# A change to a kernel

A Trainium2 kernel in Tile. Each change is traced through the code before it is run; then its result is given, and at the end why.

## The inputs

The reference program's inputs, by name, type and shape:

~~~text
x: float32 [4, 512, 512]
ctx_512: float32 [4, 512, 128]
g_xattn: float32 [2]
g_ffn: float32 [2]
L0_xattn_Wq: float32 [128, 128]
L0_xattn_Wk: float32 [128, 128]
L0_xattn_gamma_raw: float32 []
L0_ffn_w_gate: float32 [2048, 512]
L0_ffn_w_up: float32 [2048, 512]
L0_ffn_w_down: float32 [512, 2048]
L1_xattn_Wq: float32 [2048, 512]
L1_xattn_w_kc_q: float32 [16, 128, 384]
L1_xattn_w_kc_kv: float32 [16, 128, 128]
L1_xattn_W_qr: float32 [16, 384, 64]
L1_xattn_W_kr: float32 [16, 128, 64]
L1_xattn_Wo: float32 [512, 2048]
L1_ffn_w_norm: float32 [512]
L1_ffn_w_gv: float32 [4096, 512]
L1_ffn_w_out: float32 [512, 2048]
~~~

## The kernel

This version passes the check below.

~~~python
import math
from contextlib import ExitStack
import concourse.bass as bass
import concourse.tile as tile
from concourse import mybir
from concourse.masks import make_identity
from concourse._compat import with_exitstack
F32 = mybir.dt.float32
BF = mybir.dt.bfloat16
AF = mybir.ActivationFunctionType
ALU = mybir.AluOpType
AX = mybir.AxisListType
P = 128
B, S, D = 4, 512, 512
NT = S // P
NC = D // P
FF = 2048
NF = FF // P
DC = 128
NH = 16
DQ = 384
TOPK = max(1, int(S * 0.3))
SIM_SCALE = 1.0 / (math.sqrt(32.0) * 4.0)
EPS = 1e-5
MAGIC = 12582912.0
GONE = -3.0e38
F8 = mybir.dt.float8e4
@with_exitstack
def flamingo_kernel(
    ctx: ExitStack,
    tc: tile.TileContext,
    x, cx, cxT, g_x, g_f, gamma_raw,
    wq0T, wk0T, gateT, upT, downT,
    wqh, wkcq, wkckv, wqr, wkr, woT,
    w_norm, gvT, outT,
    had, cosq, sinq, cosk, sink,
    out,
):
    nc = tc.nc
    const = ctx.enter_context(tc.tile_pool(name="const", bufs=1))
    small = ctx.enter_context(tc.tile_pool(name="small", bufs=4))
    xp = ctx.enter_context(tc.tile_pool(name="xp", bufs=8))
    dram = ctx.enter_context(tc.tile_pool(name="dram", bufs=1, space=bass.MemoryType.DRAM))
    bp = ctx.enter_context(tc.tile_pool(name="bg", bufs=1))
    hp = ctx.enter_context(tc.tile_pool(name="heads", bufs=2))
    wp = ctx.enter_context(tc.tile_pool(name="attn", bufs=2))
    ps = ctx.enter_context(tc.tile_pool(name="ps", bufs=4, space=bass.MemoryType.PSUM))
    pst = ctx.enter_context(tc.tile_pool(name="pst", bufs=2, space=bass.MemoryType.PSUM))
    psb = ctx.enter_context(tc.tile_pool(name="psb", bufs=2, space=bass.MemoryType.PSUM))
    def mm_ps(name):
        return ps.tile([P, 512], F32, tag="mm", name=name)
    def tr_ps(name):
        return pst.tile([P, 4, P], F32, tag="tr", name=name)
    alone = [True]
    turn_of = {"tr": 0, "big": 0, "front": 0}
    def mine(kind, every):
        turn_of[kind] += 1
        return not alone[0] or turn_of[kind] % every == 0
    def bg_ps(name):
        return psb.tile([P, 512], F32, tag="bg", name=name)
    def gate_ps(name):
        return mm_ps(name) if alone[0] else bg_ps(name)
    def bg_tr(name, dt=F32):
        if mine("tr", 4):
            return psb.tile([P, 4, P], dt, tag="bg", name=name)
        return pst.tile([P, 4, P], dt, tag="tr", name=name)
    def two_k(tag, bufs, name):
        return bp.tile([P, 512], F32, tag=tag, name=name, bufs=bufs)
    def front_t(name):
        if mine("front", 2):
            return two_k("front", 3, name)
        return wp.tile([P, 512], F32, tag="pp", name=name, bufs=7)
    def gate_t(name):
        if alone[0]:
            return wp.tile([P, 512], F32, tag="ro", name=name, bufs=7)
        return two_k("gate", 2, name)
    def back_t(name):
        return two_k("back", 2, name)
    def big(name):
        turn_of["big"] += 1
        if not alone[0] or turn_of["big"] % 5 in (1, 3, 0):
            return bp.tile([P, FF], F32, tag="big", name=name, bufs=3)
        t = wp.tile([P, NT, S], F32, tag="pT", name=name)
        return t.rearrange("p j s -> p (j s)")
    ident = const.tile([P, P], F32, tag="ident", name="ident")
    make_identity(nc, ident)
    identb = const.tile([P, P], BF, tag="identb", name="identb")
    nc.vector.tensor_copy(identb, ident)
    ones = const.tile([P, P], F32, tag="ones", name="ones")
    nc.vector.memset(ones, 1.0)
    magic = const.tile([P, 2], F32, tag="magic", name="magic")
    nc.vector.memset(magic[:, 0:1], MAGIC)
    nc.vector.memset(magic[:, 1:2], -MAGIC)
    had_sb = const.tile([P, P], F32, tag="had", name="had_sb")
    nc.scalar.dma_start(had_sb, had)
    wqk = const.tile([P, 2, DC], F32, tag="wqk", name="wqk")
    nc.scalar.dma_start(wqk[:, 0, :], wq0T)
    nc.scalar.dma_start(wqk[:, 1, :], wk0T)
    cos_q = const.tile([P, 3, S], F32, tag="cosq", name="cos_q")
    sin_q = const.tile([P, 3, S], F32, tag="sinq", name="sin_q")
    gx_raw = const.tile([P, 5], F32, tag="graw", name="gx_raw")
    nc.scalar.dma_start(gx_raw[:, 0:2], g_x.partition_broadcast(P))
    nc.scalar.dma_start(gx_raw[:, 2:4], g_f.partition_broadcast(P))
    nc.scalar.dma_start(gx_raw[:, 4:5], gamma_raw.partition_broadcast(P))
    gt = const.tile([P, 4], F32, tag="gt", name="gt")
    nc.scalar.activation(gt, gx_raw[:, 0:4], AF.Tanh)
    tgx0, tgx1, tgf0, tgf1 = (gt[:, i : i + 1] for i in range(4))
    gam = const.tile([P, 1], F32, tag="gam", name="gam")
    nc.scalar.activation(gam, gx_raw[:, 4:5], AF.Sigmoid)
    c_keep = const.tile([P, 1], F32, tag="ck", name="c_keep")
    nc.vector.tensor_scalar(c_keep, gam, -1.0, 1.0, ALU.mult, ALU.add)
    nc.vector.tensor_tensor(c_keep, c_keep, tgx0, ALU.mult)
    c_new = const.tile([P, 1], F32, tag="cn", name="c_new")
    nc.vector.tensor_scalar(c_new, gam, 0.5, tgx0, ALU.mult, ALU.mult)
    def drain(gen):
        try:
            while True:
                next(gen)
        except StopIteration as e:
            return e.value
    def rsqrt_cols(v, n, name):
        w = small.tile([P, n], F32, tag="rs_w", name=f"w_{name}")
        r = small.tile([P, n], F32, tag="rs_r", name=f"r_{name}")
        t = small.tile([P, n], F32, tag="rs_t", name=f"t_{name}")
        nc.vector.tensor_scalar(w, v, EPS, None, ALU.add)
        nc.scalar.activation(t, w, AF.Sqrt)
        nc.vector.reciprocal(r, t)
        nc.vector.tensor_tensor(t, r, r, ALU.mult)
        nc.vector.tensor_tensor(t, t, w, ALU.mult)
        nc.vector.tensor_scalar(t, t, -0.5, 1.5, ALU.mult, ALU.add)
        nc.vector.tensor_tensor(r, r, t, ALU.mult)
        return r
    def ln_stats(tiles, name):
        k = len(tiles)
        st = small.tile([P, k, 6], F32, tag=f"ln_st{k}", name=f"st_{name}")
        mv = small.tile([P, k, 2], F32, tag=f"ln_mv{k}", name=f"mv_{name}")
        for j, t in enumerate(tiles):
            nc.vector.bn_stats(st[:, j, :], t)
            nc.vector.bn_aggr(mv[:, j, :], st[:, j, :])
        return mv, rsqrt_cols(mv[:, :, 1], k, name)
    def ln_tile(dst, src, j, mv, r):
        nc.vector.tensor_scalar(
            dst, src, mv[:, j, 0:1], r[:, j : j + 1], ALU.subtract, ALU.mult
        )
    def scales(amax, mul, name):
        m = small.tile([P, 1], F32, tag="as_m", name=f"m_{name}")
        nc.vector.tensor_scalar(m, amax, mul, EPS, ALU.mult, ALU.max)
        sc = small.tile([P, 1], F32, tag="as_s", name=f"s_{name}")
        nc.vector.reciprocal(sc, m)
        nc.vector.tensor_scalar(sc, sc, 127.0, mul, ALU.mult, ALU.mult)
        return m, sc
    def turned(src, dst, n, name):
        for k in range(n):
            pt = bg_tr(f"ptq_{name}_{k}", BF)
            for c in range(4):
                nc.tensor.transpose(pt[:, c, :], src[:, (4 * k + c) * P : (4 * k + c + 1) * P], identb)
            nc.scalar.copy(dst[:, 4 * k : 4 * k + 4, :], pt)
    def unmagic(dst, src):
        if alone[0]:
            nc.scalar.activation(dst, src, AF.Identity, bias=magic[:, 1:2])
        else:
            nc.vector.tensor_scalar(dst, src, MAGIC, None, ALU.subtract)
    marks = {}
    def ternary(specs, names, hold):
        found = []
        def piece(src, inner, i, name):
            t = big(f"{name}{i}")
            marks["load"] = nc.sync.dma_start(
                t if inner == 1 else t.rearrange("p (c o) -> p c o", c=inner), src(i)
            )
            return t
        for (src, inner, n, dst, count), name in zip(specs, names):
            acc = small.tile([P, n], F32, tag=f"wacc{n}", name=f"acc_{name}")
            held = []
            for i in range(n):
                t = piece(src, inner, i, f"sa_{name}")
                held.append(t)
                junk = bp.tile([P, FF], BF, tag="q", name=f"ja_{name}{i}") if hold else t
                nc.scalar.activation(junk, t, AF.Abs, accum_out=acc[:, i : i + 1])
                yield 4.0
            tot = small.tile([P, 1], F32, tag="wtot", name=f"tot_{name}")
            nc.vector.tensor_reduce(tot, acc, AX.X, ALU.add)
            pt = bg_ps(f"pt_{name}")
            marks["sum"] = nc.tensor.matmul(pt[:, 0:1], ones, tot, start=True, stop=True)
            sc = const.tile([P, 1], F32, tag=f"ws_{name}", name=f"ws_{name}")
            nc.vector.tensor_scalar(sc, pt[:, 0:1], 1.0 / count, EPS, ALU.mult, ALU.max)
            inv = const.tile([P, 1], F32, tag=f"wi_{name}", name=f"wi_{name}")
            nc.vector.reciprocal(inv, sc)
            found.append(sc)
            for i in range(n):
                t = held[i] if hold else piece(src, inner, i, f"sb_{name}")
                nc.scalar.activation(t, t, AF.Identity, scale=inv, bias=magic[:, 0:1])
                marks["sign"] = nc.scalar.activation(
                    dst(i), t, AF.Sign, bias=magic[:, 1:2], saturate=False
                )
                yield 4.0
        return found
    def feed_weights(first, name):
        wa = bp.tile([P, NC, 2 * FF], F8, tag="wa", name=f"wa_{name}")
        wd = bp.tile([P, NF, D], F8, tag="wd", name=f"wd_{name}")
        down = (downT if first else outT).rearrange("(t c p) o -> t p c o", p=P, c=4)
        last = (
            lambda i: down[i], 4, NF // 4,
            lambda i: wd[:, 4 * i : 4 * i + 4, :].rearrange("p c o -> p (c o)"), FF * D,
        )
        if first:
            rows = lambda w: (lambda i: w[i * P : (i + 1) * P, :])
            specs = [
                (rows(gateT), 1, NC, lambda i: wa[:, i, FF:], FF * D),
                (rows(upT), 1, NC, lambda i: wa[:, i, :FF], FF * D),
                last,
            ]
            sg, su, sd = yield from ternary(specs, [f"{name}g", f"{name}u", f"{name}d"], True)
        else:
            part = lambda i: slice((i % 2) * FF, (i % 2 + 1) * FF)
            specs = [
                (
                    lambda i: gvT[(i // 2) * P : (i // 2 + 1) * P, part(i)], 1, 2 * NC,
                    lambda i: wa[:, i // 2, part(i)], 2 * FF * D,
                ),
                last,
            ]
            sg, sd = yield from ternary(specs, [f"{name}v", f"{name}d"], False)
            su = sg
        gd = const.tile([P, 1], F32, tag=f"gd_{name}", name=f"gd_{name}")
        nc.vector.tensor_tensor(gd, sd, tgf0 if first else tgf1, ALU.mult)
        return wa, wd, sg, su, gd
    def woven(*gens):
        live = list(gens)
        while live:
            for gen in list(live):
                try:
                    yield next(gen)
                except StopIteration:
                    live.remove(gen)
    def gated(u, zq, wa, dg, y):
        for o in range(4):
            pg = gate_ps(f"pg_{u}_{o}")
            pu = gate_ps(f"pu_{u}_{o}")
            for pw, at in ((pg, FF + o * 512), (pu, o * 512)):
                for c in range(NC):
                    nc.tensor.matmul(
                        pw, zq[:, c, :], wa[:, c, at : at + 512],
                        start=(c == 0), stop=(c == NC - 1),
                    )
            sg = gate_t(f"sg_{u}_{o}")
            nc.scalar.activation(sg, pg, AF.Silu, scale=dg)
            nc.vector.tensor_tensor(y[:, o * 512 : (o + 1) * 512], sg, pu, ALU.mult)
            yield 0.9
    reached = []
    def tiles(name, ready, wa, back, spread):
        def gate(j):
            zq, dg, du = ready[j]
            y = big(f"ya_{name}_{j}")
            return gated(f"{name}_{j}", zq, wa, dg, y), back(j, y, du)
        def go(gen, parts):
            for _ in range(parts):
                next(gen, None)
        if not alone[0]:
            last = iter(())
            for j in range(NT):
                if j == 2:
                    reached.append(name)
                front, behind = gate(j)
                yield from woven(front, last)
                last = behind
            yield from last
            return
        front, cur = gate(0)
        drain(front)
        last = None
        for j in range(NT):
            front, after = gate(j + 1) if j + 1 < NT else (iter(()), None)
            for k in range(8 if spread else 4):
                if spread:
                    go(cur, 1)
                if k % 2 == 0 or not spread:
                    go(front, 1)
                yield 0.0
            if spread:
                if last:
                    go(last, 4)
                go(cur, 4)
            else:
                go(cur, 4)
            if last:
                drain(last)
            last, cur = cur, after
        drain(last)
        yield 0.0
    def projected(u, z, mul, wd, gd, last):
        parts = 4 if alone[0] and last else 1
        amax = small.tile([P, 1], F32, tag="amax", name=f"amaxh_{u}")
        width = FF // parts
        part = lambda t, k: t[:, k * width : (k + 1) * width]
        if parts > 1:
            am = small.tile([P, parts], F32, tag="amp", name=f"amp_{u}", bufs=1)
            for k in range(parts):
                nc.vector.tensor_reduce(
                    am[:, k : k + 1], part(z, k), AX.X, ALU.max, apply_absolute_value=True
                )
            nc.vector.tensor_reduce(amax, am, AX.X, ALU.max)
        else:
            nc.vector.tensor_reduce(amax, z, AX.X, ALU.max, apply_absolute_value=True)
        yield 2.3
        m, sc = scales(amax, mul, f"h{u}")
        q = bp.tile([P, FF], BF, tag="q", name=f"q_{u}")
        if parts == 1:
            nc.vector.tensor_scalar(z, z, sc, MAGIC, ALU.mult, ALU.add)
            yield 1.9
            unmagic(q, z)
            yield 1.3
        else:
            for k in range(parts):
                nc.vector.tensor_scalar(part(z, k), part(z, k), sc, MAGIC, ALU.mult, ALU.add)
                unmagic(part(q, k), part(z, k))
            yield 1.6
            yield 1.6
        zT = bp.tile([P, NF, P], BF, tag="zT", name=f"zT_{u}")
        turned(q, zT, 4, f"h{u}")
        col = small.tile([P, 1], F32, tag="cols", name=f"col_{u}")
        nc.vector.tensor_scalar(col, m, 1.0 / 127.0, gd, ALU.mult, ALU.mult)
        yield 0.4
        pd = bg_ps(f"pd_{u}")
        for c in range(NF):
            nc.tensor.matmul(
                pd, zT[:, c, :], wd[:, c, :], start=(c == 0), stop=(c == NF - 1)
            )
        return pd, col
    xs = {}
    FILL = 800
    def adjacency(b):
        cT = front_t(f"cT_{b}")
        nc.sync.dma_start(cT, cxT[:, b * S : (b + 1) * S])
        proj = []
        for i in range(2):
            pq = bg_ps(f"pq_{b}_{i}")
            nc.tensor.matmul(pq, wqk[:, i, :], cT, start=True, stop=True)
            t = bp.tile([P, S], F32, tag=f"qk{i}", name=f"qk{i}_{b}")
            nc.scalar.copy(t, pq)
            proj.append(t)
        qT, kT = proj
        if alone[0]:
            adj = hp.tile([P, NT, S], F32, tag="hT", name=f"adj_{b}", bufs=1)
        else:
            adj = big(f"adj_{b}").rearrange("p (j s) -> p j s", j=NT)
        rounds = (TOPK + 7) // 8
        at = (TOPK - 1) % 8
        for two in range(0, NT, 2):
            if two == (0 if alone[0] else NT - 2):
                for k in range(NT):
                    t = xp.tile([P, D], F32, tag="x", name=f"x{b}_{k}")
                    nc.sync.dma_start(t, x[(b * NT + k) * P : (b * NT + k + 1) * P, :])
                    xs[b, k] = t
            pair = range(two, two + 2)
            sims, works, m8 = {}, {}, {}
            for j in pair:
                i = f"{b}_{j}"
                psim = bg_ps(f"psim_{i}")
                nc.tensor.matmul(psim, qT[:, j * P : (j + 1) * P], kT, start=True, stop=True)
                sims[j] = gate_t(f"sim_{i}")
                nc.scalar.activation(sims[j], psim, AF.Copy, scale=SIM_SCALE)
                works[j] = back_t(f"work_{i}")
            cur = dict(sims)
            for r in range(rounds):
                with tc.high_priority(offset=-FILL):
                    for j in pair:
                        m8[j] = small.tile([P, 8], F32, tag="m8", name=f"m8_{b}_{j}_{r}")
                        nc.vector.max(m8[j], cur[j])
                yield 1.3
                with tc.high_priority(offset=-FILL):
                    if r < rounds - 1:
                        for j in pair:
                            nc.vector.match_replace(works[j], m8[j], cur[j], GONE)
                            cur[j] = works[j]
                yield 1.4
            for j in pair:
                sg = front_t(f"sig_{b}_{j}")
                nc.scalar.activation(sg, sims[j], AF.Sigmoid)
                nc.vector.scalar_tensor_tensor(
                    adj[:, j, :], sims[j], m8[j][:, at : at + 1], sg, ALU.is_ge, ALU.mult
                )
        mv, r = ln_stats([xs[b, j] for j in range(NT)], f"a{b}")
        kr = small.tile([P, NT], F32, tag="ckr", name=f"ckr_{b}")
        nc.vector.tensor_scalar(kr, r, c_keep, None, ALU.mult)
        km = small.tile([P, NT], F32, tag="ckm", name=f"ckm_{b}")
        nc.vector.scalar_tensor_tensor(km, mv[:, :, 0], -1.0, kr, ALU.mult, ALU.mult)
        nc.vector.tensor_scalar(kr, kr, 1.0, None, ALU.add)
        yield 5.0
        for j in range(NT):
            i = f"{b}_{j}"
            pt = gate_ps(f"padj_{i}").rearrange("p (k q) -> p k q", k=NT)
            for k in range(NT):
                nc.tensor.transpose(pt[:, k, :], adj[:, k, j * P : (j + 1) * P], ident)
            if alone[0]:
                nc.scalar.activation(
                    xs[b, j], xs[b, j], AF.Identity, bias=km[:, j : j + 1], scale=kr[:, j : j + 1]
                )
            else:
                nc.vector.tensor_scalar(
                    xs[b, j], xs[b, j], kr[:, j : j + 1], km[:, j : j + 1], ALU.mult, ALU.add
                )
            sym = front_t(f"sym_{i}")
            nc.vector.tensor_tensor(sym, adj[:, j, :], pt.rearrange("p k q -> p (k q)"), ALU.add)
            nc.vector.scalar_tensor_tensor(
                xs[b, j], sym, c_new, xs[b, j], ALU.mult, ALU.add
            )
            yield 2.0
    def butterfly(src, dst, pat, parts):
        s4 = src.rearrange(pat, t=2, **parts)
        d4 = dst.rearrange(pat, t=2, **parts)
        return (
            (d4[:, :, 0, :], s4[:, :, 0, :], s4[:, :, 1, :], ALU.add),
            (d4[:, :, 1, :], s4[:, :, 0, :], s4[:, :, 1, :], ALU.subtract),
        )
    def feed0(b, w):
        wa, wd, s_gate, s_up, gd = w
        quick = alone[0]
        if not quick:
            mv, r = ln_stats([xs[b, j] for j in range(NT)], f"f{b}")
            yield 4.5
        ready = []
        for j in range(NT):
            u = f"f{b}_{j}"
            n = front_t(f"n_{u}")
            h = front_t(f"h_{u}")
            if quick:
                mv, r = ln_stats([xs[b, j]], f"f{b}_{j}")
                ln_tile(n, xs[b, j], 0, mv, r)
            else:
                ln_tile(n, xs[b, j], j, mv, r)
            for src, dst, g in ((n, h, 2), (h, n, 1)):
                for args in butterfly(src, dst, "p (g t q) -> p g t q", {"g": g}):
                    (nc.vector if quick else nc.gpsimd).tensor_tensor(*args)
            pt = bg_tr(f"pn_{u}")
            for c in range(NC):
                nc.tensor.transpose(pt[:, c, :], n[:, c * P : (c + 1) * P], ident)
            hT_ = front_t(f"hT_{u}")
            nc.scalar.copy(hT_, pt.rearrange("p c q -> p (c q)"))
            pz = bg_ps(f"pza_{u}")
            for c in range(NC):
                cols = slice(c * P, (c + 1) * P)
                nc.tensor.matmul(pz[:, cols], hT_[:, cols], had_sb, start=True, stop=True)
            amax = small.tile([P, 1], F32, tag="amax", name=f"amaxa_{u}")
            nc.vector.tensor_reduce(amax, pz, AX.X, ALU.max, apply_absolute_value=True)
            yield 1.2
            m, sc = scales(amax, 1.0 / math.sqrt(D), f"a{u}")
            dg = small.tile([P, 1], F32, tag="dg", name=f"dg_{u}", bufs=6)
            nc.vector.tensor_scalar(dg, m, 1.0 / 127.0, s_gate, ALU.mult, ALU.mult)
            du = small.tile([P, 1], F32, tag="du", name=f"du_{u}", bufs=6)
            nc.vector.tensor_scalar(du, m, 1.0 / 127.0, s_up, ALU.mult, ALU.mult)
            nc.vector.tensor_scalar(h, pz, sc, MAGIC, ALU.mult, ALU.add)
            q = bp.tile([P, D], BF, tag="qa", name=f"qa_{u}")
            unmagic(q, h)
            zq = bp.tile([P, NC, P], BF, tag="zq", name=f"zq_{u}", bufs=4)
            turned(q, zq, 1, f"a{u}")
            ready.append((zq, dg, du))
            yield 2.0
        def back(j, ya, du):
            u = f"f{b}_{j}"
            yb = big(f"yb_{u}")
            for src, dst, g in ((ya, yb, 8), (yb, ya, 4), (ya, yb, 2), (yb, ya, 1)):
                for args in butterfly(src, dst, "p (g t q) -> p g t q", {"g": g}):
                    nc.vector.tensor_tensor(*args)
                    yield 1.3
            for k in range(4):
                pt = bg_tr(f"ph_{u}_{k}")
                for c in range(4):
                    at = (4 * k + c) * P
                    nc.tensor.transpose(pt[:, c, :], ya[:, at : at + P], ident)
                hT_ = back_t(f"yT_{u}_{k}")
                nc.scalar.copy(hT_, pt.rearrange("p c q -> p (c q)"))
                pz = bg_ps(f"pzh_{u}_{k}")
                for c in range(4):
                    cols = slice(c * P, (c + 1) * P)
                    nc.tensor.matmul(pz[:, cols], hT_[:, cols], had_sb, start=True, stop=True)
                nc.scalar.activation(
                    yb[:, k * 512 : (k + 1) * 512], pz, AF.Copy, scale=1.0 / math.sqrt(FF)
                )
                yield 0.3
            pd, col = yield from projected(u, yb, du, wd, gd, j == NT - 1)
            nc.vector.scalar_tensor_tensor(xs[b, j], pd, col, xs[b, j], ALU.mult, ALU.add)
            yield 0.8
        yield from tiles(f"f{b}", ready, wa, back, True)
    def feed1(b, w, wn):
        wa, wd, s_gv, _, gd = w
        xr = []
        for j in range(NT):
            if (b, j) in spilled:
                t = xp.tile([P, D], F32, tag="x", name=f"xr{b}_{j}")
                nc.sync.dma_start(t, spilled[b, j])
            else:
                t = xs[b, j]
            xr.append(t)
        mv, r = ln_stats(xr, f"g{b}")
        v = small.tile([P, NT], F32, tag="rms_v", name=f"rv_{b}")
        nc.vector.tensor_tensor(v, r, r, ALU.mult)
        nc.vector.tensor_tensor(v, v, mv[:, :, 1], ALU.mult)
        rr = rsqrt_cols(v, NT, f"rms{b}")
        quick = alone[0]
        if quick:
            cols = small.tile([P, 4, NT], F32, tag="g_cols", name=f"gc_{b}", bufs=1)
            ca, cc, ka, kc = (cols[:, k, :] for k in range(4))
            nc.vector.tensor_tensor(ca, r, rr, ALU.mult)
            nc.vector.scalar_tensor_tensor(cc, mv[:, :, 0], -1.0, ca, ALU.mult, ALU.mult)
        yield 5.5
        ready = []
        for j in range(NT):
            u = f"g{b}_{j}"
            n = front_t(f"n_{u}")
            if quick:
                nc.scalar.activation(
                    n, xr[j], AF.Identity, bias=cc[:, j : j + 1], scale=ca[:, j : j + 1]
                )
                nc.vector.tensor_tensor(n, n, wn, ALU.mult)
            else:
                ln_tile(n, xr[j], j, mv, r)
                nc.vector.scalar_tensor_tensor(xr[j], n, tgf1, xr[j], ALU.mult, ALU.add)
                nc.vector.scalar_tensor_tensor(n, n, rr[:, j : j + 1], wn, ALU.mult, ALU.mult)
            amax = small.tile([P, 1], F32, tag="amax", name=f"amaxg_{u}")
            nc.vector.tensor_reduce(amax, n, AX.X, ALU.max, apply_absolute_value=True)
            yield 2.7
            m, sc = scales(amax, 1.0, f"g{u}")
            du = small.tile([P, 1], F32, tag="du", name=f"du_{u}", bufs=6)
            nc.vector.tensor_scalar(du, m, 1.0 / 127.0, s_gv, ALU.mult, ALU.mult)
            nc.vector.tensor_scalar(n, n, sc, MAGIC, ALU.mult, ALU.add)
            q = bp.tile([P, D], BF, tag="qa", name=f"qa_{u}")
            unmagic(q, n)
            zq = bp.tile([P, NC, P], BF, tag="zq", name=f"zq_{u}", bufs=4)
            turned(q, zq, 1, f"g{u}")
            ready.append((zq, du, du))
            yield 1.8
        if quick:
            nc.vector.tensor_scalar(ka, r, tgf1, None, ALU.mult)
            nc.vector.tensor_tensor(kc, ka, mv[:, :, 0], ALU.mult)
            nc.vector.tensor_scalar(ka, ka, 1.0, None, ALU.add)
        def back(j, y, du):
            u = f"g{b}_{j}"
            if quick:
                nc.vector.tensor_scalar(
                    xr[j], xr[j], ka[:, j : j + 1], kc[:, j : j + 1], ALU.mult, ALU.subtract
                )
            pd, col = yield from projected(u, y, du, wd, gd, j == NT - 1)
            res = back_t(f"res_{u}")
            nc.vector.scalar_tensor_tensor(res, pd, col, xr[j], ALU.mult, ALU.add)
            i = b * NT + j
            nc.sync.dma_start(out[i * P : (i + 1) * P, :], res)
            yield 0.8
        yield from tiles(f"g{b}", ready, wa, back, False)
    NG = NH // 2
    kv, hT = {}, {}
    om_d, kr_d = {}, {}
    spilled = {}
    def ahead():
        cos_k = wp.tile([P, NT, DC], F32, tag="rs", name="cos_k", bufs=3)
        nc.gpsimd.dma_start(cos_k, cosk)
        sin_k = wp.tile([P, NT, DC], F32, tag="rs", name="sin_k", bufs=3)
        nc.gpsimd.dma_start(sin_k, sink)
        kvT = []
        hf = DC // 2
        for b in range(B):
            cb = wp.tile([P, NT, DC], F32, tag="qh", name=f"cb_{b}")
            nc.gpsimd.dma_start(cb, cx[b * S : (b + 1) * S, :].rearrange("(j p) d -> p j d", p=P))
            t = const.tile([P, NT, DC], F32, tag=f"kv{b}", name=f"kv_{b}")
            nc.gpsimd.tensor_tensor(t, cb, cos_k, ALU.mult)
            rt = wp.tile([P, NT, DC], F32, tag="rs", name=f"rt_{b}", bufs=3)
            nc.gpsimd.tensor_tensor(rt[:, :, :hf], cb[:, :, hf:], sin_k[:, :, :hf], ALU.mult)
            nc.gpsimd.tensor_tensor(rt[:, :, hf:], cb[:, :, :hf], sin_k[:, :, hf:], ALU.mult)
            nc.gpsimd.tensor_tensor(t, t, rt, ALU.add)
            kv[b] = t
        yield
        for h in range(NH):
            wv = hp.tile([P, DC], F32, tag="wk", name=f"wv_{h}", bufs=3)
            nc.sync.dma_start(wv, wkckv[h])
            wo = wp.tile([P, D], F32, tag="rs", name=f"wo_{h}", bufs=3)
            nc.sync.dma_start(wo, woT[h])
            po = mm_ps(f"pO_{h}")
            nc.tensor.matmul(po, wv, wo, start=True, stop=True)
            om = wp.tile([P, D], F32, tag="cxo", name=f"oms_{h}", bufs=3)
            nc.scalar.copy(om, po)
            d = dram.tile([P, D], F32, tag=f"om{h}", name=f"omd_{h}")
            nc.gpsimd.dma_start(d, om)
            om_d[h] = d
            yield
        for b in range(B):
            pt = tr_ps(f"pkv_{b}")
            for j in range(NT):
                nc.tensor.transpose(pt[:, j, :], kv[b][:, j, :], ident)
            tT = two_k("gate", 2, f"kvT_{b}") if b < 2 else hp.tile([P, S], F32, tag="om", name=f"kvT_{b}")
            nc.scalar.copy(tT, pt.rearrange("p j q -> p (j q)"))
            kvT.append(tT)
            yield
        for g in range(NG):
            wk = hp.tile([P, P], F32, tag="wk", name=f"wk_{g}", bufs=3)
            nc.sync.dma_start(wk, wkr[g])
            for b in range(B):
                pk = mm_ps(f"pk_{b}_{g}")
                nc.tensor.matmul(pk, wk, kvT[b], start=True, stop=True)
                k = wp.tile([P, S], F32, tag="cxo", name=f"krs_{b}_{g}", bufs=3)
                nc.scalar.copy(k, pk)
                d = dram.tile([P, S], F32, tag=f"kr{b}_{g}", name=f"krd_{b}_{g}")
                nc.gpsimd.dma_start(d, k)
                kr_d[b, g] = d
                yield
    def hidden_T(b):
        mv, r = ln_stats([xs[b, j] for j in range(NT)], f"q{b}")
        t = hp.tile([P, NC, S], F32, tag="hT", name=f"hT_{b}", bufs=1)
        for j in range(NT):
            n = wp.tile([P, D], F32, tag="pp", name=f"nq_{b}_{j}", bufs=7)
            ln_tile(n, xs[b, j], j, mv, r)
            pt = tr_ps(f"phT_{b}_{j}")
            for c in range(NC):
                nc.tensor.transpose(pt[:, c, :], n[:, c * P : (c + 1) * P], ident)
            nc.scalar.copy(t[:, :, j * P : (j + 1) * P], pt)
        hT[b] = t
    def query_weights(b, g):
        u = f"{b}_{g}"
        wqs = []
        for i in range(2):
            wq = hp.tile([P, NC, P], F32, tag="wq", name=f"wq_{u}_{i}")
            nc.sync.dma_start(wq, wqh[2 * g + i])
            wqs.append(wq)
        wc = hp.tile([P, 6 * P], F32, tag="wc", name=f"wc_{u}", bufs=1)
        nc.sync.dma_start(wc, wkcq[g])
        wr = hp.tile([P, 3 * P], F32, tag="wr", name=f"wr_{u}", bufs=1)
        nc.sync.dma_start(wr, wqr[g])
        return wqs, wc, wr
    def out_weights(b, g):
        oms = []
        for h in (2 * g, 2 * g + 1):
            om = hp.tile([P, D], F32, tag="om", name=f"om_{b}_{h}")
            nc.sync.dma_start(om, om_d[h])
            oms.append(om)
        return oms
    def halves(o, lhs, rhs, **flags):
        nc.tensor.matmul(o[64:, :], lhs[1], rhs[1], skip_group_check=True, **flags)
        with tc.high_priority():
            nc.tensor.matmul(o[:64, :], lhs[0], rhs[0], skip_group_check=True, **flags)
    class Pair:
        def __init__(self, b, g):
            self.b, self.g, self.u = b, g, f"{b}_{g}"
            self.qhs, self.ros, self.pps = [], {}, {}
        def head(self, i):
            pq = mm_ps(f"pqh_{self.u}_{i}")
            for c in range(NC):
                nc.tensor.matmul(
                    pq, self.wqs[i][:, c, :], hT[self.b][:, c, :],
                    start=(c == 0), stop=(c == NC - 1),
                )
            qh = wp.tile([P, S], F32, tag="qh", name=f"qh_{self.u}_{i}")
            nc.scalar.copy(qh, pq)
            self.qhs.append(qh)
        def rope(self, i):
            both = []
            for o in range(2):
                pb = mm_ps(f"pb_{self.u}_{i}_{o}")
                at = (2 * i + o) * P
                nc.tensor.matmul(
                    pb, self.wc[:, at : at + P], self.qhs[i if i < 2 else o], start=True, stop=True
                )
                both.append(pb)
            for o in range(2):
                t = o if i < 2 else 2
                ro = wp.tile([P, S], F32, tag="ro", name=f"ro_{self.u}_{i}_{o}", bufs=7)
                rs = wp.tile([P, S], F32, tag="rs", name=f"rs_{self.u}_{i}_{o}", bufs=3)
                nc.vector.tensor_tensor(ro, both[o], cos_q[:, t, :], ALU.mult)
                if i < 2:
                    nc.vector.tensor_tensor(rs, both[1 - o], sin_q[:, t, :], ALU.mult)
                else:
                    for to, fro in ((slice(0, 64), slice(64, P)), (slice(64, P), slice(0, 64))):
                        nc.vector.tensor_tensor(rs[to, :], both[o][fro, :], sin_q[to, t, :], ALU.mult)
                nc.gpsimd.tensor_tensor(ro, ro, rs, ALU.add)
                self.ros[i, o] = ro
        def rotated(self):
            wr, ros, u = self.wr, self.ros, self.u
            self.kr = wp.tile([P, S], F32, tag="kr", name=f"kr_{u}", bufs=1)
            nc.sync.dma_start(self.kr, kr_d[self.b, self.g])
            pr = mm_ps(f"pr_{u}")
            for o in range(3):
                at = 2 * o * 64
                halves(
                    pr, (wr[:, at : at + 64], wr[:, at + 64 : at + P]),
                    (ros[0, o], ros[1, o]) if o < 2 else (ros[2, 0], ros[2, 1]),
                    start=(o == 0), stop=(o == 2),
                )
            self.qr = wp.tile([P, S], F32, tag="qr", name=f"qr_{u}", bufs=1)
            nc.scalar.copy(self.qr, pr)
            self.pT = [
                wp.tile([P, NT, S], F32, tag="pT", name=f"pT_{u}_{i}") for i in range(2)
            ]
        def scores(self, j):
            pss = []
            for i in range(2):
                half = slice(64 * i, 64 * i + 64)
                p = mm_ps(f"pss_{self.u}_{i}_{j}")
                args = (p, self.qr[half, j * P : (j + 1) * P], self.kr[half, :])
                if i == 0:
                    nc.tensor.matmul(*args, start=True, stop=True)
                else:
                    with tc.high_priority():
                        nc.tensor.matmul(*args, start=True, stop=True)
                pss.append(p)
            for i in range(2):
                v = f"{self.u}_{i}_{j}"
                nm = small.tile([P, 1], F32, tag="nm", name=f"nm_{v}")
                nc.vector.tensor_reduce(nm, pss[i], AX.X, ALU.max, negate=True)
                pp = wp.tile([P, S], F32, tag="pp", name=f"pp_{v}", bufs=7)
                sm = small.tile([P, 1], F32, tag="sm", name=f"sm_{v}")
                nc.scalar.activation(pp, pss[i], AF.Exp, bias=nm, accum_out=sm)
                rs = small.tile([P, 1], F32, tag="rsm", name=f"rsm_{v}")
                nc.vector.reciprocal(rs, sm)
                nc.scalar.activation(pp, pp, AF.Copy, scale=rs)
                self.pps[i, j] = pp
        def turn(self, j):
            for i in range(2):
                pt = tr_ps(f"ppt_{self.u}_{i}_{j}")
                pp = self.pps.pop((i, j))
                for l in range(NT):
                    nc.tensor.transpose(pt[:, l, :], pp[:, l * P : (l + 1) * P], ident)
                nc.scalar.copy(self.pT[i][:, :, j * P : (j + 1) * P], pt)
        def attended(self):
            self.cxo = []
            for i in range(2):
                pc = mm_ps(f"pc_{self.u}_{i}")
                for l in range(NT):
                    nc.tensor.matmul(
                        pc, kv[self.b][:, l, :], self.pT[i][:, l, :],
                        start=(l == 0), stop=(l == NT - 1),
                    )
                cxo = wp.tile([P, S], F32, tag="cxo", name=f"cxo_{self.u}_{i}", bufs=3)
                nc.scalar.copy(cxo, pc)
                self.cxo.append(cxo)
        def added(self):
            for j in range(NT):
                po = mm_ps(f"po_{self.u}_{j}")
                for i in range(2):
                    nc.tensor.matmul(
                        po, self.cxo[i][:, j * P : (j + 1) * P], self.oms[i],
                        start=(i == 0), stop=(i == 1),
                    )
                t = xs[self.b, j]
                nc.vector.scalar_tensor_tensor(t, po, tgx1, t, ALU.mult, ALU.add)
    def begin(b, g):
        p = Pair(b, g)
        p.wqs, p.wc, p.wr = query_weights(b, g)
        return p
    def attention(first):
        order = [(b, g) for b in range(B) for g in range(NG)]
        cur = first
        for at, (b, g) in enumerate(order):
            nxt = begin(*order[at + 1]) if at + 1 < len(order) else None
            cur.oms = out_weights(b, g)
            fresh = nxt is not None and nxt.b != b
            for j in range(NT):
                cur.scores(j)
                if nxt:
                    if j == 0:
                        if fresh:
                            hidden_T(nxt.b)
                        nxt.head(0)
                    elif j == 1:
                        nxt.rope(0)
                        nxt.head(1)
                    elif j == 2:
                        nxt.rope(1)
                    else:
                        nxt.rope(2)
                if j > 1:
                    cur.turn(j - 2)
                yield b, g
            cur.turn(NT - 2)
            cur.turn(NT - 1)
            if nxt:
                nxt.rotated()
            cur.attended()
            cur.added()
            if g == NG - 1 and b < B - 1:
                for j in range(NT):
                    d = dram.tile([P, D], F32, tag=f"xd{b}_{j}", name=f"xd_{b}_{j}")
                    nc.sync.dma_start(d, xs[b, j])
                    spilled[b, j] = d
            cur = nxt
    def step(gen, parts):
        for _ in range(parts):
            next(gen, None)
    a0, early, fw = adjacency(0), ahead(), feed_weights(True, "w0")
    step(early, 1)
    w0 = None
    for k in range(NT * ((TOPK + 7) // 8)):
        step(a0, 1)
        if k >= 8 and k % 2 == 0 and w0 is None:
            try:
                next(fw)
            except StopIteration as e:
                w0 = e.value
    w0 = w0 or drain(fw)
    behind = ExitStack()
    for ins in marks.values():
        behind.enter_context(tc.issue_after(ins.ins))
    with behind:
        step(early, 20)
    nc.scalar.dma_start(cos_q, cosq)
    nc.scalar.dma_start(sin_q, sinq)
    with tc.issue_after(marks["load"].ins):
        first = begin(0, 0)
    f0 = feed0(0, w0)
    step(a0, 1)
    for _ in range(NT):
        step(a0, 1)
        step(f0, 2)
    drain(a0)
    for _ in f0:
        step(early, 1)
    drain(early)
    hidden_T(0)
    first.head(0)
    first.head(1)
    for i in range(3):
        first.rope(i)
    first.rotated()
    alone[0] = False
    w1 = []
    def before(b):
        yield from adjacency(b)
        yield from feed0(b, w0)
    def last_weights():
        w1.append((yield from feed_weights(False, "w1")))
        wn = bp.tile([P, D], F32, tag="qk0", name="wn")
        nc.sync.dma_start(wn, w_norm.partition_broadcast(P))
        w1.append(wn)
        for b in range(B - 1):
            yield from feed1(b, *w1)
    total = B * NG * NT
    per = NG * NT
    jobs = [(before(b), 230.0, b * per - NT) for b in range(1, B)]
    jobs.append((last_weights(), 260.0, total))
    job = 0
    done, spent = 0, 0.0
    for _ in attention(first):
        done += 1
        while job < len(jobs):
            gen, cost, until = jobs[job]
            start = jobs[job - 1][2] if job else 0
            want = cost * (done - start) / (until - start)
            ended = False
            while spent < want or done >= until:
                if f"g{B - 2}" in reached:
                    break
                try:
                    spent += next(gen)
                except StopIteration:
                    ended = True
                    break
            if not ended:
                break
            if done < until:
                jobs[job] = (iter(()), 0.0, until)
                break
            job, spent = job + 1, 0.0
    rest = jobs[-1][0]
    while f"g{B - 2}" not in reached:
        next(rest)
    alone[0] = True
    for _ in feed1(B - 1, *w1):
        alone[0] = False
        step(rest, 2)
        alone[0] = True
    drain(rest)
def _hadamard(n):
    import numpy as np
    h = np.ones((1, 1), np.float32)
    while h.shape[0] < n:
        h = np.block([[h, h], [h, -h]])
    return np.ascontiguousarray(h, dtype=np.float32)
def _rope(length, dim):
    import numpy as np
    inv = np.float32(1.0) / np.power(
        np.float32(10000.0), np.arange(0, dim, 2, dtype=np.float32) / np.float32(dim)
    )
    f = np.arange(length, dtype=np.float32)[:, None] * inv.astype(np.float32)[None, :]
    return (
        np.repeat(np.sin(f), 2, axis=-1).astype(np.float32),
        np.repeat(np.cos(f), 2, axis=-1).astype(np.float32),
    )
def _constants():
    import numpy as np
    sin, cos = _rope(S, DQ)
    half = DQ // 2
    sign = np.where(np.arange(DQ) < half, -1.0, 1.0).astype(np.float32)
    sin = sin * sign
    order = np.concatenate(_query_chunks())
    q = lambda t: np.ascontiguousarray(t.T[order].reshape(3, P, S).transpose(1, 0, 2))
    cosq, sinq = q(cos), q(sin)
    sin, cos = _rope(S, DC)
    sin = sin * np.where(np.arange(DC) < DC // 2, -1.0, 1.0).astype(np.float32)
    k = lambda t: np.ascontiguousarray(t.reshape(NT, P, DC).transpose(1, 0, 2))
    return {"had": _hadamard(P), "cosq": cosq, "sinq": sinq, "cosk": k(cos), "sink": k(sin)}
def _query_chunks():
    import numpy as np
    half = DQ // 2
    a, c = np.arange(P), np.arange(P, half)
    return a, a + half, c, c + half
def _pair_columns(w):
    import numpy as np
    a, a1, c, c1 = _query_chunks()
    e, o = w[0::2], w[1::2]
    return np.concatenate(
        [w_[:, :, r] for w_, r in ((e, a), (e, a1), (o, a), (o, a1), (e, c), (e, c1), (o, c), (o, c1))],
        axis=2,
    )
def _pair_rows(w):
    import numpy as np
    a, a1, c, c1 = _query_chunks()
    last = np.concatenate([c, c1])
    return np.concatenate([w_[:, r] for r in (a, a1, last) for w_ in (w[0::2], w[1::2])], axis=2)
_OUT = ((B, S, D), "float32")
def kernel(**inputs):
    import numpy as np
    import concourse.bacc as bacc
    from concourse.bass_utils import run_bass_kernel_spmd as run
    a = {k: np.asarray(v) for k, v in inputs.items()}
    feeds = {
        "x": a["x"].reshape(B * S, D),
        "cx": a["ctx_512"].reshape(B * S, DC),
        "cxT": a["ctx_512"].reshape(B * S, DC).T,
        "g_x": a["g_xattn"],
        "g_f": a["g_ffn"],
        "gamma_raw": a["L0_xattn_gamma_raw"].reshape(1),
        "wq0T": a["L0_xattn_Wq"].T,
        "wk0T": a["L0_xattn_Wk"].T,
        "gateT": a["L0_ffn_w_gate"].T,
        "upT": a["L0_ffn_w_up"].T,
        "downT": a["L0_ffn_w_down"].T,
        "wqh": a["L1_xattn_Wq"].reshape(NH, P, NC, P).transpose(0, 3, 2, 1),
        "wkcq": _pair_columns(a["L1_xattn_w_kc_q"]),
        "wkckv": a["L1_xattn_w_kc_kv"],
        "wqr": _pair_rows(a["L1_xattn_W_qr"]),
        "wkr": a["L1_xattn_W_kr"].reshape(NH // 2, 2, DC, 64).transpose(0, 2, 1, 3).reshape(NH // 2, DC, P),
        "woT": a["L1_xattn_Wo"].T.reshape(NH, P, D),
        "w_norm": a["L1_ffn_w_norm"],
        "gvT": a["L1_ffn_w_gv"].T,
        "outT": a["L1_ffn_w_out"].T,
        **_constants(),
    }
    nc = bacc.Bacc("TRN2", target_bir_lowering=False, num_devices=1)
    arrays, args = {}, {}
    for name, v in feeds.items():
        v = np.ascontiguousarray(v)
        arrays[f"in_{name}"] = v
        args[name] = nc.dram_tensor(
            f"in_{name}", v.shape, mybir.dt.from_np(v.dtype), kind="ExternalInput"
        ).ap()
    args["out"] = nc.dram_tensor(
        "out_0", (B * S, D), F32, kind="ExternalOutput"
    ).ap()
    with tile.TileContext(nc) as tc:
        flamingo_kernel(tc, **args)
    r = run(nc, [arrays], core_ids=[0])
    return r.results[0]["out_0"].reshape(B, S, D)
~~~

## The check

Each version is built for the chip and then run in the instruction-level simulator with its race detector on. The run must end, and the outputs must be finite and agree with the reference within bounds. A version can fail by a data race, a semaphore race, a deadlock, NaN or inf, wrong values, a read of memory that it has not written, or a refusal by the build. The simulator fills memory that was never written with NaN and refuses most reads of bytes that still belong to an earlier tile. Tile gives a tile its slot at its first write; tiles of one tag take their slots in the order in which the code first writes them, while other ready work may be reordered; a deadlock over slots is found when the kernel is built.

## Change 1, to the kernel above

~~~diff
--- before.py
+++ after.py
@@ -556,7 +556,6 @@
         nc.gpsimd.dma_start(cos_k, cosk)
         sin_k = wp.tile([P, NT, DC], F32, tag="rs", name="sin_k", bufs=3)
         nc.gpsimd.dma_start(sin_k, sink)
-        kvT = []
         hf = DC // 2
         for b in range(B):
             cb = wp.tile([P, NT, DC], F32, tag="qh", name=f"cb_{b}")
@@ -582,26 +581,28 @@
             nc.gpsimd.dma_start(d, om)
             om_d[h] = d
             yield
-        for b in range(B):
-            pt = tr_ps(f"pkv_{b}")
-            for j in range(NT):
-                nc.tensor.transpose(pt[:, j, :], kv[b][:, j, :], ident)
-            tT = two_k("gate", 2, f"kvT_{b}") if b < 2 else hp.tile([P, S], F32, tag="om", name=f"kvT_{b}")
-            nc.scalar.copy(tT, pt.rearrange("p j q -> p (j q)"))
-            kvT.append(tT)
+        yield from keys(0)
+    def keys(b):
+        pt = bg_tr(f"pkv_{b}")
+        for j in range(NT):
+            nc.tensor.transpose(pt[:, j, :], kv[b][:, j, :], ident)
+        kvT = two_k("gate", 2, f"kvT_{b}")
+        nc.scalar.copy(kvT, pt.rearrange("p j q -> p (j q)"))
+        yield
+        for g in range(NG):
+            wk = hp.tile([P, P], F32, tag="wk", name=f"wk_{b}_{g}", bufs=3)
+            nc.sync.dma_start(wk, wkr[g])
+            pk = gate_ps(f"pk_{b}_{g}")
+            nc.tensor.matmul(pk, wk, kvT, start=True, stop=True)
+            if alone[0]:
+                k = wp.tile([P, S], F32, tag="cxo", name=f"krs_{b}_{g}", bufs=3)
+            else:
+                k = front_t(f"krs_{b}_{g}")
+            nc.scalar.copy(k, pk)
+            d = dram.tile([P, S], F32, tag=f"kr{b}_{g}", name=f"krd_{b}_{g}")
+            nc.gpsimd.dma_start(d, k)
+            kr_d[b, g] = d
             yield
-        for g in range(NG):
-            wk = hp.tile([P, P], F32, tag="wk", name=f"wk_{g}", bufs=3)
-            nc.sync.dma_start(wk, wkr[g])
-            for b in range(B):
-                pk = mm_ps(f"pk_{b}_{g}")
-                nc.tensor.matmul(pk, wk, kvT[b], start=True, stop=True)
-                k = wp.tile([P, S], F32, tag="cxo", name=f"krs_{b}_{g}", bufs=3)
-                nc.scalar.copy(k, pk)
-                d = dram.tile([P, S], F32, tag=f"kr{b}_{g}", name=f"krd_{b}_{g}")
-                nc.gpsimd.dma_start(d, k)
-                kr_d[b, g] = d
-                yield
     def hidden_T(b):
         mv, r = ln_stats([xs[b, j] for j in range(NT)], f"q{b}")
         t = hp.tile([P, NC, S], F32, tag="hT", name=f"hT_{b}", bufs=1)
@@ -821,7 +822,13 @@
     alone[0] = False
     w1 = []
     def before(b):
-        yield from adjacency(b)
+        k = keys(b)
+        for n, cost in enumerate(adjacency(b)):
+            yield cost
+            if n % 6 == 6 - 1:
+                with tc.high_priority(offset=-800):
+                    step(k, 1)
+        drain(k)
         yield from feed0(b, w0)
     def last_weights():
         w1.append((yield from feed_weights(False, "w1")))
~~~

### Trace

1. The diff, hunk by hunk.
 - In `ahead()`, `kvT = []` goes. No buffer is touched.
 - In `ahead()`, the loops over `b` and `g` that made `kvT` (tags `gate` and `om`), `pk` (tag `mm`), `krs` (tag `cxo`) and `kr_d` go. `yield from keys(0)` replaces them.
 - `keys(b)` is new: `pkv` through `bg_tr`, `kvT` through `two_k("gate", 2, ...)`, `wk` in tag `wk` with 3 slots, `pk` through `gate_ps`, `krs` in `cxo` or through `front_t`, and a DRAM tile per `(b, g)`.
 - `before(b)` now steps `keys(b)` at every sixth yield of `adjacency(b)`, under `tc.high_priority(offset=-800)`, then drains it.

2. Removed block: who still writes every `kr_d[b, g]`? `rotated` reads `kr_d[self.b, self.g]`. For b=0, `drain(early)` runs `keys(0)` fully before `first.rotated()`. For b=1, the job's `until` is 32 - 4 = 28. At done = 28 the inner loop drives `before(1)` to its end, because `done >= until` holds. The first `rotated` for b=1 is traced at the tail of pair (0, 7), after done = 32. All eight entries therefore exist by name, and the DRAM read follows a tracked write. This place closes.

3. Operands of `keys`. `kv[b]` is written in the first step of `ahead`, before any key work. The four transposes put [128,128] F32 blocks into `pt`, one 2 KiB bank. `pk` is [128,512] F32, also one bank. ScalarE copies both out to SBUF, and the DMA on `nc.gpsimd` reads SBUF. The Trainium skill's PSUM page bars GpSimd and DMA from PSUM, but neither touches it here. The operands are legal.

4. `keys(0)`: does it cycle? `alone[0]` is true, so `pk` uses `mm`, `krs` uses `cxo` with 3 slots, and `kvT_0` takes a `gate` slot. The adjacency of batch 0 puts its `sim` tiles in `ro`, because `gate_t` branches on `alone[0]`. No other live tile wants `gate`. `kvT_0` ends with its eighth matmul. This place closes.

5. `before(1)`: how many steps does `keys` get, and where? `alone[0]` is now False. TOPK = int(153.6) = 153, so `rounds` = 160 // 8 = 20. Each round yields twice, which gives n = 0..39 for the pair `two` = 0 and n = 40..79 for `two` = 2. One yield at n = 80 and four at 81..84 follow.
 Steps happen at n = 5, 11, 17, 23, 29, 35 in the first pair. The step at n = 5 runs to the first yield of `keys`: `pkv_1` and `kvT_1`. Those at n = 11 through 35 trace g = 0..4, each with `pk_1_g` and `krs_1_g`. The remaining g = 5, 6, 7 fall at n = 41, 47, 53.

6. Tag `gate`, two slots. Does `kvT_1` find one? With `alone[0]` False, `gate_t` returns `two_k("gate", 2, name)`. The order of first writes is `kvT_0`, `sim_1_0`, `sim_1_1`, `kvT_1`, `sim_1_2`, `sim_1_3`. `kvT_0` is finished and gives up its slot, and the two `sim` tiles fill both. `kvT_1` must then wait for `sim_1_0` or `sim_1_1` to be released.
 When is that? The rounds move `cur[j]` on to `works[j]`, but the lines after all twenty rounds still read the sims: `nc.scalar.activation(sg, sims[j], AF.Sigmoid)` and `nc.vector.scalar_tensor_tensor(adj[:, j, :], sims[j], m8[j][:, at : at + 1], sg, ...)`. Neither sim is free until its own `scalar_tensor_tensor` has run. A wait alone is not a cycle, since the rounds on VectorE need nothing from `keys` and may run ahead.

7. Does the release itself need something from `keys`? The `scalar_tensor_tensor` for j reads `sg`, and `sg = front_t(f"sig_{b}_{j}")`. Off `alone`, `mine("front", 2)` returns True at once, so `sig` is in tag `front` with three slots. The new `krs` comes from `k = front_t(f"krs_{b}_{g}")`, in the same tag.
 By the count of step 5, the order of first writes in `front` is `cT_1`, `krs_1_0`, `krs_1_1`, `krs_1_2`, `krs_1_3`, `krs_1_4`, `sig_1_0`, `sig_1_1`. Tiles of one tag are first written in that order, so `sig_1_0` cannot take a slot before `krs_1_4` has been written.
 `krs_1_0` is written by `nc.scalar.copy(k, pk)`, whose `pk` comes from `nc.tensor.matmul(pk, wk, kvT, ...)`, which needs `kvT_1`. The chain is: `kvT_1` waits for a sim's release; that release waits for `sig_1_0` or `sig_1_1`; those wait in `front` behind `krs_1_0` to `krs_1_4`; those wait for `kvT_1`. The chain closes on itself.

8. Could the priority change open it? `tc.high_priority(offset=-800)` moves the ready rank of the key instructions, as the rounds already do with `FILL`. Rank reorders ready work, and every member of the chain is unready for want of a slot. Order within a tag is that of the code. Three slots in `front` do not help either, since the obstacle is the order of first writes rather than their number. Either sim as the slot's donor leads to a `sig` behind the same five `krs` tiles.

9. Tag `bg`, two slots, briefly. `bg_tr` off `alone` uses `bg`, so the order is `psim_1_0`, `psim_1_1`, `pkv_1`, `pk_1_0` onward, then `psim_1_2`. `pkv_1` keeps its bank until the copy into `kvT_1`, so it stalls too, but the first pair's sims have already left theirs. This adds waiting behind the cycle and no earlier fault.

10. Tags `wk` and the DRAM tiles, briefly. `wk` has three slots and each tile is freed by its own matmul. Each DRAM tile has its own tag, `kr{b}_{g}`. No unordered access appears in either.

11. Weighing. Name coverage and operands hold, and batch 0's path is sound. The cycle across `gate` and `front` in `before(1)` is fixed by code order and does not depend on timing. It is met while slots are being assigned, before any value could go wrong. The forecast is a slot deadlock that the build finds at the first pair of batch 1.

Verdict before the run: it deadlocks (chance of passing: 4 in 100).

### Result

The version deadlocked.

~~~text
DeadlockException: Deadlock detected!
Tile x2_0_5501 (needed by I-5502, InstDMACopy from kernel.py::353) is waiting for a slot of tag 'x' of pool 'xp' (bufs=8); all of that tag's slots are held by x0_0_163, x0_1_165, x0_2_167, x0_3_169, x1_0_2430, x1_1_2432, x1_2_2434, x1_3_2436.
Tile wk_1_3_2293 (needed by I-2294, InstDMACopy from kernel.py::594) is waiting for a slot of tag 'wk' of pool 'heads' (bufs=3); all of that tag's slots are held by wk_1_0_2015, wk_1_1_2087, wk_1_2_2161.
Tile kvT_1_1954 (needed by I-1955, InstTensorCopy from kernel.py::590) is waiting for a slot of tag 'gate' of pool 'bg' (bufs=2); all of that tag's slots are held by sim_1_0_1923, sim_1_1_1928.
Tile wq_1_1_0_5245 (needed by I-5246, InstDMACopy from kernel.py::622) is waiting for a slot of tag 'wq' of pool 'heads' (bufs=2); all of that tag's slots are held by wq_1_0_0_4833, wq_1_0_1_4835.
Tile wc_1_1_5249 (needed by I-5250, InstDMACopy from kernel.py::625) is waiting for a slot of tag 'wc' of pool 'heads' (bufs=1); all of that tag's slots are held by wc_1_0_4837.
Tile wr_1_1_5251 (needed by I-5252, InstDMACopy from kernel.py::627) is waiting for a slot of tag 'wr' of pool 'heads' (bufs=1); all of that tag's slots are held by wr_1_0_4839.
Tile om_1_0_5253 (needed by I-5254, InstDMACopy from kernel.py::633) is waiting for a slot of tag 'om' of pool 'heads' (bufs=2); all of that tag's slots are held by om_0_14_4841, om_0_15_4843.
If the tiles on a line above must be live at the same time, raise bufs= for their tag or give some of them another tag.
  line 963, in kernel: with tile.TileContext(nc) as tc:
~~~

## Trying a fix

Step 7 found this cycle: `kvT_1` (I-1955) waits for a `gate` slot while `sim_1_0` and `sim_1_1` hold both, and `wk_1_3` queues behind `kvT_1`. The repair takes batches 1 to 3's `kvT` out of `gate`, into `front`, ahead of the `krs` and `sig` tiles.

~~~diff
--- before.py
+++ after.py
@@ -587,5 +587,8 @@
         for j in range(NT):
             nc.tensor.transpose(pt[:, j, :], kv[b][:, j, :], ident)
-        kvT = two_k("gate", 2, f"kvT_{b}")
+        if alone[0]:
+            kvT = two_k("gate", 2, f"kvT_{b}")
+        else:
+            kvT = two_k("front", 3, f"kvT_{b}")
         nc.scalar.copy(kvT, pt.rearrange("p j q -> p (j q)"))
         yield
~~~

`kvT_1` now follows `cT_1` in `front`, whose tiles end without a sim's release. It keeps one of three slots until n = 53, leaving two for `krs_1_0` to `krs_1_7`, `sig_1_0` and `sig_1_1`, each short-lived. The last matmul precedes the second pair's `sig` and the three-tile use in `feed0`. No space is added, and `turn_of` is untouched. The remaining risk is a later fault that the deadlock hid. Chance of passing: 85 in 100.

The patched version passed the check.

The run confirms that the build orders the program and that outputs pass; the patched version was not run on a chip. The patch cures the fault and keeps the weaving, giving up one `front` slot until n = 53. The forecast's "whose tiles end without a sim's release" is too wide: `sig_1_2` reads `sim_1_2`, which needs an earlier sim's slot. `cT_1`, `sig_1_0` and `sig_1_1` need no such release. The wait of `wk_1_3` comes from the message; step 7 did not find it.

## Why change 1 failed

The rule that decides the case is the check's own: tiles of one tag are first written in the order in which the code writes them. It ties a held sim's release, through its `sig` tile, to the `krs` tiles written earlier in `front`. The message does not name `front`, so that edge rests on the rule.

Before the change, `kvT` took `gate` slots only while `alone[0]` was true, when the sims used `ro`, and no `krs` was written in `front`.

On a chip. The build stops while the instructions are being ordered, so no program exists and nothing reaches a chip.

The trace in hindsight. Step 6 decided half of the case by listing the first writes in `gate` and noting that both sims outlive the rounds. Step 7 supplied the return path through `front`, using step 5's count of five `krs` tiles before `sig_1_0`, which recounts correctly. Step 8's doubt, whether the lowered priority could open the chain, is settled by the deadlock. Its clause that every member of the chain is unready for want of a slot is false: the matmul into `pk_1_0` and the copy into `krs_1_0` are unready for want of data, which comes from `kvT_1`. The patched version passed with the same `krs` tiles ahead of `sig_1_0` in `front`, so it was enough to take `kvT_1` out of `gate`.

To carry over. When work woven into a loop takes a slot in a tag whose tiles stay live to the loop's end, list the first writes of every tag that both sides share. Check whether the release of the held tile needs a later tile of a tag in which the new work writes earlier, and whether those earlier writes themselves wait for the held slot.
